# A change to a kernel

A Trainium2 kernel in Tile for eight cores. Each change is traced through the code before it is run; then its result is given, and at the end why.

## The inputs

From the reference program:

~~~python
kernel_name = 'mk_flamingo_gated_d2_seqx_r8_c36bc8'
~~~

The reference program's inputs, by name, type and shape, before any split over the cores:

~~~text
x: bfloat16 [8, 56, 128]
ctx_1024: bfloat16 [8, 1500, 128]
g_xattn: bfloat16 [2]
g_ffn: bfloat16 [2]
L0_xattn_Wq: bfloat16 [128, 128]
L0_xattn_bq: bfloat16 [128]
L0_xattn_Wk: bfloat16 [128, 128]
L0_xattn_bk: bfloat16 [128]
L0_xattn_Wv: bfloat16 [128, 128]
L0_xattn_bv: bfloat16 [128]
L0_xattn_Wo: bfloat16 [128, 128]
L0_xattn_bo: bfloat16 [128]
L0_ffn_Wr: bfloat16 [128, 8]
L0_ffn_W1: bfloat16 [8, 128, 512]
L0_ffn_b1: bfloat16 [8, 512]
L0_ffn_W2: bfloat16 [8, 512, 128]
L0_ffn_b2: bfloat16 [8, 128]
L1_xattn_Wk: bfloat16 [128, 128]
L1_xattn_Wv: bfloat16 [128, 128]
L1_xattn_bv: bfloat16 [128]
L1_xattn_Wq: bfloat16 [128, 128]
L1_xattn_bq: bfloat16 [128]
L1_xattn_Wo: bfloat16 [128, 128]
L1_xattn_bo: bfloat16 [128]
L1_ffn_w1: bfloat16 [512, 128]
L1_ffn_conv_w: bfloat16 [512, 1, 3]
L1_ffn_conv_b: bfloat16 [512]
L1_ffn_w2: bfloat16 [128, 512]
~~~

## The kernel

This version passes the check below.

~~~python
import numpy as np
import ml_dtypes
import concourse.bass as bass
import concourse.tile as tile
from concourse import mybir
F32 = mybir.dt.float32
BF = mybir.dt.bfloat16
F16 = mybir.dt.float16
ALU = mybir.AluOpType
ACT = mybir.ActivationFunctionType
AX = mybir.AxisListType
S = 56
D = 128
H = 16
E = 8
NT = 12
KT = 125
NK = 1500
EPS = 1e-5
MAGIC = 12582912.0
LNEXP = "natural_log_exp_and_others"
def input_shard_spec():
    b = ("core_a", "core_b", "hbm")
    return {"x": (b, None, None), "ctx_1024": (b, None, None)}
def kernel(tc, ins, outs):
    nc = tc.nc
    V, A, G, T = nc.vector, nc.scalar, nc.gpsimd, nc.tensor
    out = outs[0]
    p = np.arange(128)
    cb = np.zeros((128, 128 + 448), np.float32)
    cb[:, 0:128] = np.arange(128)[None, :]
    diag = np.full((128, E, S), 99.0, np.float32)
    for t in range(S):
        diag[t, :, t] = np.arange(E)
    cb[:, 128:] = diag.reshape(128, -1)
    const_b = nc.inline_tensor(cb.astype(ml_dtypes.bfloat16), "const_b")
    with (
        tc.sbuf_pool(name="w", bufs=1) as wp,
        tc.sbuf_pool(name="s", bufs=1) as sp,
        tc.psum_pool(name="pacc", bufs=1) as pacc,
        tc.psum_pool(name="pm", bufs=3, reuse_waits="tile") as pm,
    ):
        kept = {}
        sfx = [""]
        def W(name, shape, dt=BF):
            if name not in kept:
                kept[name] = wp.tile(shape, dt, name=name)
            return kept[name]
        def st(name, shape, dt=F32):
            return sp.tile(shape, dt, name=name + sfx[0])
        def mps(name, shape, dt=F32):
            return pm.tile(shape, dt, name=name, tag="m")
        psc_cm = tc.psum_pool(name="psc", bufs=2)
        psc = psc_cm.__enter__()
        sched = tc.manual_schedule()
        sched.__enter__()
        x_sb = W("x_sb", [S, D])
        ctx = W("ctx", [KT, NT, D])
        ctx_d = ins["ctx_1024"][0].rearrange("(p t) d -> p t d", t=NT)
        wq, wk, wv, wo = (W("w" + n, [D, D]) for n in "qkvo")
        cB = W("cB", [128, 576])
        dma = nc.sync.dma_start
        dma(out=x_sb[:], in_=ins["x"][0])
        dma(out=ctx[:, 0:2, :], in_=ctx_d[:, 0:2, :])
        dma(out=wk[:], in_=ins["L0_xattn_Wk"][:, :])
        dma(out=wq[:], in_=ins["L0_xattn_Wq"][:, :])
        dma(out=ctx[:, 2:6, :], in_=ctx_d[:, 2:6, :])
        dma(out=wv[:], in_=ins["L0_xattn_Wv"][:, :])
        dma(out=ctx[:, 6:12, :], in_=ctx_d[:, 6:12, :])
        dma(out=wo[:], in_=ins["L0_xattn_Wo"][:, :])
        wr = W("wr", [D, E])
        dma(out=wr[:], in_=ins["L0_ffn_Wr"][:, :])
        lwk, lwv, lwq, lwo = (W("l" + n, [D, D]) for n in ("wk", "wv", "wq", "wo"))
        f1 = W("f1", [128, 4, D])
        f2 = W("f2", [D, 512])
        cw = W("cw", [128, 4, 3])
        dma(out=f1[:], in_=ins["L1_ffn_w1"].rearrange("(p c) d -> p c d", c=4))
        dma(out=f2[:], in_=ins["L1_ffn_w2"][:, :])
        dma(out=cw[:], in_=ins["L1_ffn_conv_w"].rearrange("(p c) o k -> p c (o k)", c=4))
        for t_, k_ in ((lwk, "Wk"), (lwq, "Wq"), (lwo, "Wo"), (lwv, "Wv")):
            dma(out=t_[:], in_=ins["L1_xattn_" + k_][:, :])
        dma(out=cB[:], in_=const_b[:, :])
        w1 = W("w1", [D, E, 512])
        w2 = W("w2", [128, E, 4, D])
        w1d = ins["L0_ffn_W1"].rearrange("e d f -> d e f")
        w2d = ins["L0_ffn_W2"].rearrange("e (p c) d -> p e c d", c=4)
        for i in range(2):
            dma(out=w1[:, 4 * i:4 * i + 4], in_=w1d[:, 4 * i:4 * i + 4])
        for i in range(4):
            dma(out=w2[:, 2 * i:2 * i + 2], in_=w2d[:, 2 * i:2 * i + 2])
        row_list = [
            ("bq", "L0_xattn_bq", 128), ("gx", "g_xattn", 2), ("gf", "g_ffn", 2), ("bv", "L0_xattn_bv", 128),
            ("bo", "L0_xattn_bo", 128), ("bv1", "L1_xattn_bv", 128), ("bq1", "L1_xattn_bq", 128),
            ("bo1", "L1_xattn_bo", 128), ("cvb", "L1_ffn_conv_b", 512),
        ]
        rows = W("rows", [1, sum(n for _, _, n in row_list)])
        ro = {}
        off = 0
        for nm_, key, n in row_list:
            ro[nm_] = (off, n, key)
            off += n
        def row(nm_):
            o, n, _ = ro[nm_]
            return rows[0:1, o:o + n]
        def load_row(nm_, eng=G):
            eng.dma_start(out=row(nm_), in_=ins[ro[nm_][2]][:].unsqueeze(0))
        ones_b = W("ones_b", [128, 128])
        V.memset(ones_b[:], 1.0)
        zero_b = W("zero_b", [128, 128])
        V.memset(zero_b[:], 0.0)
        bank = pacc.tile([128, 512], F32, name="bank")
        def warm(*ns, into=bank):
            for n in ns:
                T.matmul(into[:, 256:256 + n], zero_b[:], ones_b[:, 0:1].to_broadcast([128, n]), start=True, stop=True,
                         skip_group_check=True)
        warm(*([256] * 10))
        epsc = W("epsc", [128, 1], F32)
        V.memset(epsc[:], EPS)
        ctxT = W("ctxT", [D, 1504])
        V.memset(ctxT[:, NK:1504], 0.0)
        kT = W("kT", [D, 1504])
        V.memset(kT[:, NK:1504], 0.0)
        vvX = W("vvX", [KT, NT, 272])
        onX = W("onX", [KT, 56])
        V.memset(vvX[:].bitcast(F32), 0.0)
        V.memset(onX[:], 0.0)
        V.memset(onX[:, 24:32], 1.0)
        idb_t = W("idb", [128, 128])
        G.affine_select(out=idb_t[:], in_=ones_b[:], pattern=[[-1, 128]], compare_op=ALU.is_equal,
                        fill=0.0, base=0, channel_multiplier=1)
        idb = idb_t[:]
        load_row("bq")
        hm0 = W("hm0", [128, H])
        G.affine_select(out=hm0[:], in_=ones_b[:, 0:H], pattern=[[-8, H]],
                        compare_op=ALU.is_ge, fill=0.0, base=0, channel_multiplier=1)
        hm1 = W("hm1", [128, H])
        G.affine_select(out=hm1[:], in_=hm0[:], pattern=[[8, H]],
                        compare_op=ALU.is_ge, fill=0.0, base=7, channel_multiplier=-1)
        hmask = W("hmask", [128, 8, S])
        for hh in range(2):
            G.tensor_copy(hmask[64 * hh:64 * hh + 64],
                          hm1[64 * hh:64 * hh + 64, 8 * hh:8 * hh + 8].unsqueeze(2).to_broadcast([64, 8, S]))
        for nm_ in ("gx", "gf", "bv", "bv1", "bq1", "bo"):
            load_row(nm_)
        for nm_ in ("bo1", "cvb"):
            load_row(nm_)
        idf_t = W("idf", [128, 128], F32)
        G.tensor_copy(idf_t[:], idb)
        idf = idf_t[:]
        ones_f = W("ones_f", [128, 128], F32)
        G.memset(ones_f[:], 1.0)
        b1 = W("b1", [128, 512])
        b2 = W("b2", [128, D])
        G.memset(b1[:], 0.0)
        G.memset(b2[:], 0.0)
        G.dma_start(out=b1[0:E, :], in_=ins["L0_ffn_b1"][:, :])
        G.dma_start(out=b2[0:E, :], in_=ins["L0_ffn_b2"][:, :])
        cmat = W("cmat", [128, 128])
        G.tensor_scalar(cmat[:], idb, -1.0 / D, None, ALU.add)
        oh = W("oh", [S, 128])
        G.memset(oh[:], 0.0)
        ohs = W("ohs", [S, 128])
        G.memset(ohs[:], 0.0)
        idh = W("idh", [S, S], F16)
        G.tensor_copy(idh[:], idb[0:S, 0:S])
        xqT = W("xqT", [D, 58], BF)
        G.memset(xqT[:], 0.0)
        xc3 = W("xc3", [S, 129], F32)
        G.memset(xc3[:, 128:129], float(1e-5 * np.sqrt(EPS)))
        am2 = W("am2", [S, 3], F32)
        G.memset(am2[:, 2:3], 1e-5)
        m15 = W("m15", [128, 1], F32)
        G.memset(m15[:], -1536.0)
        p15 = W("p15", [128, 1], F32)
        G.memset(p15[:], 1536.0)
        cvb = W("cvb_r", [1, 4, 128])
        G.tensor_copy(cvb[:], row("cvb").rearrange("o (p c) -> o c p", c=4))
        A.preload_act_table_set(LNEXP)
        def rstd(name, src, scale):
            l = st(name + "_ln", [S, 1])
            A.activation(l[:], src, ACT.Ln, bias=epsc[0:S], scale=scale)
            r = st(name + "_r", [S, 1])
            A.activation(r[:], l[:], ACT.Exp, scale=-0.5)
            return r
        def stats(name, ap):
            b6 = st(name + "_b6", [S, 6])
            V.bn_stats(b6[:], ap)
            mv = st(name + "_mv", [S, 2])
            V.bn_aggr(mv[:], b6[:])
            return mv
        CK = [(0, 2), (2, 4), (6, 4), (10, 2)]
        def ctx_t(c):
            t0, n = CK[c]
            cps = mps("ctxT_ps", [128, 4, 128], BF)
            for j in range(n):
                T.transpose(cps[:, j, 0:KT], ctx[:, t0 + j, :], idb[0:KT, 0:KT])
            return cps
        def ctx_ev(c, cps, cp):
            t0, n = CK[c]
            cp(ctxT[:, KT * t0:KT * (t0 + n)].rearrange("p (j k) -> p j k", j=n), cps[:, 0:n, 0:KT])
        def k_proj(c):
            t0, n = CK[c]
            kps = mps("k_ps", [128, 500])
            T.matmul(kps[:, 0:KT * n], wk[:], ctxT[:, KT * t0:KT * (t0 + n)], start=True, stop=True)
            return kps
        def k_ev(c, kps, cp):
            t0, n = CK[c]
            cp(kT[:, KT * t0:KT * (t0 + n)], kps[:, 0:KT * n])
        def v_proj(c):
            t0, n = CK[c]
            vps = mps("v_ps", [128, 4, 128])
            for j in range(n):
                t = t0 + j
                T.matmul(vps[:, j, :], ctxT[:, KT * t:KT * t + 128], wv[:], start=True, stop=True)
            dst = vvX[:, t0:t0 + n, 0:256].rearrange("p t (w y) -> p t w y", y=32)[:, :, :, 0:16]
            V.tensor_copy(dst, vps[0:KT, 0:n, :].rearrange("p t (w y) -> p t w y", y=16))
        mv = stats("l1", x_sb[:])
        r0 = rstd("l1", mv[:, 1:2], 1.0)
        cps = ctx_t(0)
        ctx_ev(0, cps, A.copy)
        warm(256, 256, 128)
        xh = st("xh", [S, D], BF)
        V.tensor_scalar_sub(xh[:], x_sb[:], mv[:, 0:1])
        Dr0 = st("Dr0", [S, S], BF)
        V.tensor_scalar_mul(Dr0[:], idb[0:S, 0:S], r0[:])
        xhT_ps = mps("xhT_ps", [128, S])
        T.matmul(xhT_ps[:], xh[:], Dr0[:], start=True, stop=True)
        kps = k_proj(0)
        k_ev(0, kps, A.copy)
        xhT = st("xhT", [D, S], BF)
        V.tensor_copy(xhT[:], xhT_ps[:])
        qT_ps = mps("qT_ps", [128, S])
        T.matmul(qT_ps[:], row("bq"), ones_b[0:1, 0:S], start=True, stop=False)
        T.matmul(qT_ps[:], wq[:], xhT[:], start=False, stop=True)
        qblk = st("qblk", [D, 8, S], BF)
        V.tensor_tensor(qblk[:], qT_ps[:].unsqueeze(1).to_broadcast([D, 8, S]), hmask[:], op=ALU.mult)
        cps = ctx_t(1)
        ctx_ev(1, cps, A.copy)
        cps = ctx_t(2)
        ctx_ev(2, cps, V.tensor_copy)
        sc_t = {}
        pT_t = {}
        acc = bank[:, 0:2 * S].rearrange("p (w s) -> p w s", w=2)
        den = bank[:, 2 * S:3 * S]
        SC0 = float(1.0 / np.sqrt(8.0))
        def scores(t):
            sc = psc.tile([128, 2, 512], F32, name="sc", tag="sc")
            n = KT if t == 1 else 128
            for hh in range(2):
                T.matmul(sc[0:n, hh, 0:448], kT[64 * hh:64 * hh + 64, KT * t:KT * t + n], qblk[64 * hh:64 * hh + 64],
                         start=True, stop=True, tile_position=(64 * hh, 0))
            sc_t[t] = sc
        def expo(t, split=False):
            pT = wp.tile([KT, H * S], BF, name="pT", tag="pT", bufs=5)
            if split:
                for hh in range(2):
                    A.activation(pT[:, 448 * hh:448 * hh + 448], sc_t[t][0:KT, hh, 0:448], ACT.Exp, scale=SC0)
            else:
                A.activation(pT[:].rearrange("p (a b) -> p a b", a=2), sc_t[t][0:KT, :, 0:448], ACT.Exp, scale=SC0)
            pT_t[t] = pT
        def pv(t):
            pT = pT_t[t]
            for g in range(2):
                for j in range(4):
                    h = 4 * j + 2 * g
                    T.matmul(acc[32 * j:32 * j + 32], vvX[:, t, 64 * j + 16 * g:64 * j + 16 * g + 32],
                             pT[:, S * h:S * h + 2 * S], start=(t == 0 and g == 0), stop=(t == NT - 1 and g == 1),
                             tile_position=(0, 32 * j), skip_group_check=True)
            for i in range(4):
                for j in range(4):
                    h = 4 * j + i
                    T.matmul(den[32 * j:32 * j + 32], onX[:, 24 - 8 * i:56 - 8 * i], pT[:, S * h:S * h + S],
                             start=False, stop=(t == NT - 1 and i == 3), tile_position=(0, 32 * j),
                             skip_group_check=True)
        scores(0)
        expo(0)
        kps = k_proj(1)
        k_ev(1, kps, V.tensor_copy)
        scores(1)
        expo(1)
        v_proj(0)
        cps = ctx_t(3)
        ctx_ev(3, cps, V.tensor_copy)
        def f0():
            kps = k_proj(2)
            k_ev(2, kps, V.tensor_copy)
        def f0b():
            v_proj(1)
        def f1_():
            kps = k_proj(3)
            k_ev(3, kps, V.tensor_copy)
        def f1b():
            v_proj(2)
        def f1c():
            v_proj(3)
            V.tensor_scalar(ajunk[:], f1[:].rearrange("p c d -> p (c d)"), 0.0, None, ALU.max, ALU.add,
                            accum_out=asum[:, 0:1])
            V.tensor_scalar(ajunk[:], f2[:], 0.0, None, ALU.max, ALU.add, accum_out=asum[:, 1:2])
        ajunk = W("ajunk", [128, 512])
        asum = W("asum", [128, 2], F32)
        tg = W("tg", [128, 4], F32)
        bc2 = W("bc2", [128, 3])
        bvb = W("bvb", [128, 2, S])
        woX = W("woX", [D, 2, 256])
        par = W("par", [128, 2], F32)
        wst = W("wst", [D, 6], F32)
        wst2 = W("wst2", [D, 2], F32)
        def f2_():
            ws_ps = mps("ws_ps", [128, 2])
            for i in range(2):
                for c in range(4):
                    lw = f1[:, c, :] if i == 0 else f2[:, 128 * c:128 * c + 128]
                    T.matmul(ws_ps[:, i:i + 1], lw, ones_b[:, 0:1], start=(c == 0), stop=(c == 3))
            V.scalar_tensor_tensor(asum[:], asum[:], 2.0, ws_ps[:], ALU.mult, ALU.subtract)
        def f2b():
            tg_ps = mps("tg_ps", [128, 4])
            o = ro["gx"][0]
            T.matmul(tg_ps[:], ones_b[0:1, :], rows[0:1, o:o + 4], start=True, stop=True)
            A.activation(tg[:], tg_ps[:], ACT.Exp, scale=2.0)
            bc2_ps = mps("bc2_ps", [128, 3])
            for i, n_ in enumerate(("bv", "bv1", "bq1")):
                T.matmul(bc2_ps[:, i:i + 1], row(n_), ones_b[0:1, 0:1], start=True, stop=True)
            V.tensor_copy(bc2[:], bc2_ps[:])
            V.tensor_scalar_add(tg[:], tg[:], 1.0)
            V.tensor_copy(bvb[:], bc2[:, 0:2].unsqueeze(2).to_broadcast([128, 2, S]))
            V.reciprocal(tg[:], tg[:])
            V.bn_stats(wst[:], wo[:])
            V.tensor_scalar(tg[:], tg[:], -2.0, 1.0, ALU.mult, ALU.add)
            V.bn_aggr(wst2[:], wst[:])
            V.tensor_reduce(par[:], hm1[:].rearrange("p (a b) -> p b a", b=2), AX.X, ALU.add)
            for i in range(2):
                G.tensor_scalar(woX[:, i, 0:128], wo[:], par[:, i:i + 1], None, ALU.mult)
            for i in range(2):
                G.tensor_scalar(woX[:, i, 128:256], wo[:], wst2[:, 0:1], par[:, i:i + 1], ALU.subtract, ALU.mult)
        am = W("am", [128, 2], F32)
        ws = W("ws", [128, 2], F32)
        xr = W("xr", [S, 2, D], F32)
        wrc = W("wrc", [D, E], F32)
        def f3_():
            c0_ps = mps("c0_ps", [S, 128])
            T.matmul(c0_ps[:], bvb[:, 0, :], wo[:], start=True, stop=False)
            T.matmul(c0_ps[:], ones_b[0:1, 0:S], row("bo"), start=False, stop=True)
            wrs_ps = mps("wrs_ps", [128, E])
            T.matmul(wrs_ps[:], ones_b[:], wr[:], start=True, stop=True)
            V.scalar_tensor_tensor(xr[:, 0, :], c0_ps[:], tg[0:S, 0:1], x_sb[:], ALU.mult, ALU.add)
            V.scalar_tensor_tensor(wrc[:], wrs_ps[:], -1.0 / D, wr[:], ALU.mult, ALU.add)
        def f3b():
            am_ps = mps("am_ps", [128, 2])
            T.matmul(am_ps[:], ones_f[:], asum[:], start=True, stop=True)
            V.tensor_scalar(am[:], am_ps[:], 1.0 / 65536.0, 1e-5, ALU.mult, ALU.max)
            V.reciprocal(ws[:], am[:])
        t1a, t1b, t1 = (W("t1" + n, [128, 512]) for n in ("a", "b", ""))
        t2a, t2b, t2 = (W("t2" + n, [128, 512]) for n in ("a", "b", ""))
        cwf = W("cwf", [128, 4, 3], F32)
        tks = [W("tk%d" % k, [128, 4, D]) for k in range(3)]
        f1v = f1[:].rearrange("p c d -> p (c d)")
        def tap(k):
            G.tensor_tensor(tks[k][:], t1[:].rearrange("p (c d) -> p c d", c=4),
                            cwf[:, :, k:k + 1].to_broadcast([128, 4, D]), op=ALU.mult)
        xrT = W("xrT", [D, S], F32)
        bqk = W("bqk", [D, S])
        fsc = W("fsc", [128, 1], F32)
        def f4_():
            xrT_ps = mps("xrT_ps", [128, S])
            T.transpose(xrT_ps[:], xr[:, 0, :], idf[0:S, 0:S])
            V.tensor_copy(xrT[:], xrT_ps[:])
            xmv = stats("xr", xr[:, 0, :])
            V.tensor_scalar_sub(xr[:, 1, :], xr[:, 0, :], xmv[:, 0:1])
        for n, fs in enumerate(((f0, f0b), (f1_, f1b), (f1c, f2b), (f2_,), (f3_,))):
            scores(2 * n + 2)
            expo(2 * n + 2)
            for f in fs:
                f()
            scores(2 * n + 3)
            expo(2 * n + 3)
            if n == 4:
                f3b()
                f4_()
            pv(2 * n)
            pv(2 * n + 1)
        pv(10)
        pv(11)
        psc_cm.__exit__(None, None, None)
        pt_cm = tc.psum_pool(name="pt", bufs=4, reuse_waits="tile")
        pt = pt_cm.__enter__()
        def tps(name, shape, dt=F32):
            return pt.tile(shape, dt, name=name, tag="t")
        flag = []
        tot = W("tot", [1, 1], mybir.dt.int32)
        xo = W("xo", [S, D])
        def neg_max_row(name, mx3, n):
            mx = st(name + "_m", [n, 1], BF)
            V.tensor_reduce(mx[:], mx3[:], AX.X, ALU.max)
            r_ps = bank[0:1, 384:384 + n]
            T.matmul(r_ps, mx[:], idb[0:n, 0:n], start=True, stop=True)
            r = st(name, [1, n], BF)
            V.tensor_scalar_mul(r[:], r_ps, -1.0)
            return r[:]
        Mb = W("Mb", [D, D])
        Mc = W("Mc", [D, D])
        lwoT = W("lwoT", [D, 256])
        Nb = W("Nb", [D, 256])
        c1 = W("c1", [S, D], F32)
        def tail(safe):
            if not safe:
                G.tensor_scalar(t2a[:], f2[:], ws[:, 1:2], 0.5, ALU.mult, ALU.is_gt)
            rec = st("rec", [128, S])
            V.reciprocal(rec[:], den)
            if not safe:
                cl0 = st("cl0", [128, S])
                ok0 = st("ok0", [128, S], BF)
            nm = st("nm", [128, 2, S], BF)
            V.tensor_tensor(nm[:], acc, rec[:].unsqueeze(1).to_broadcast([128, 2, S]), op=ALU.mult)
            if not safe:
                V.tensor_scalar(t1a[:], f1v, ws[:, 0:1], 0.5, ALU.mult, ALU.is_gt)
            wps = {}
            def w1k_t(k):
                wps[k] = mps("w1k_ps", [128, 4, 128], BF)
                for c in range(4):
                    T.transpose(wps[k][:, c, :], tks[k][:, c, :], idb)
            def w1k_build(k):
                w1k_t(k)
                V.tensor_copy(w1k[:, k], wps[k][:])
            w1k = W("w1k", [D, 3, 4, 128])
            if not safe:
                M_ps = mps("M_ps", [128, 128])
                T.matmul(M_ps[:], lwq[:], lwk[:], start=True, stop=True)
                A.copy(Mb[:], M_ps[:])
                woT_ps = mps("woT_ps", [128, 256])
                T.matmul(woT_ps[:, 0:128], lwo[:], idb, start=True, stop=True)
                T.matmul(woT_ps[:, 128:256], lwo[:], cmat[:], start=True, stop=True)
                wt = tps("wt", [128, 512])
                warm(256, 256, 256, into=wt)
                A.copy(lwoT[:], woT_ps[:])
                Mc_ps = mps("Mc_ps", [128, 128])
                T.matmul(Mc_ps[:], cmat[:], Mb[:], start=True, stop=True)
                A.copy(Mc[:], Mc_ps[:])
                N_ps = mps("N_ps", [128, 256])
                T.matmul(N_ps[:], lwv[:], lwoT[:], start=True, stop=True)
                A.activation(Nb[:], N_ps[:], ACT.Copy, scale=tg[:, 1:2])
                warm(128, into=wt)
            x1T_ps = tps("x1T_ps", [128, S])
            for i in range(2):
                T.matmul(x1T_ps[:], woX[:, i, 0:128], nm[:, i], start=(i == 0), stop=(i == 1))
            x1_ps = tps("x1_ps", [S, 128])
            for i in range(2):
                T.matmul(x1_ps[:], nm[:, i], woX[:, i, 128:256], start=(i == 0), stop=(i == 1))
            if not safe:
                warm(256, 256, into=wt)
            x1T = st("x1T", [D, S])
            V.scalar_tensor_tensor(x1T[:], x1T_ps[:], tg[:, 0:1], xrT[:], ALU.mult, ALU.add)
            xc1 = st("xc1", [S, D])
            V.scalar_tensor_tensor(xc1[:], x1_ps[:], tg[0:S, 0:1], xr[:, 1, :], ALU.mult, ALU.add)
            rl_ps = tps("rl_ps", [S, E])
            T.matmul(rl_ps[:], x1T[:], wrc[:], start=True, stop=True)
            if not safe:
                c1_ps = tps("c1_ps", [S, 128])
                T.matmul(c1_ps[:], bvb[:, 1, :], lwoT[:, 0:128], start=True, stop=False)
                T.matmul(c1_ps[:], ones_b[0:1, 0:S], row("bo1"), start=False, stop=True)
                bqk_ps = mps("bqk_ps", [128, 1])
                T.matmul(bqk_ps[:], lwk[:], bc2[:, 2:3], start=True, stop=True)
            warm(*([256] * 6))
            sq = st("sq", [S, D])
            ss1 = st("ss1", [S, 1])
            A.activation(sq[:], xc1[:], ACT.Square, accum_out=ss1[:])
            r1 = rstd("l2", ss1[:], 1.0 / D)
            m8 = st("m8", [S, 8])
            V.max(m8[:], rl_ps[:])
            ix = st("ix", [S, 8], mybir.dt.uint32)
            V.max_index(ix[:], m8[:], rl_ps[:])
            z0 = st("z0", [S, E])
            V.tensor_scalar_sub(z0[:], rl_ps[:], m8[:, 0:1])
            ixf = st("ixf", [S, 1])
            V.tensor_copy(ixf[:], ix[:, 0:1])
            xh1 = st("xh1", [S, D], BF)
            A.activation(xh1[:], xc1[:], ACT.Copy, scale=r1[:])
            ex = st("ex", [S, E])
            esum = st("esum", [S, 1])
            A.activation(ex[:], z0[:], ACT.Exp, scale=r1[:], accum_out=esum[:])
            A.preload_act_table(ACT.Gelu)
            G.tensor_scalar(oh[:, 0:E], cB[0:S, 0:E], ixf[:], None, ALU.is_equal)
            B1 = st("B1", [S, E, S], BF)
            xm_ps = [tps("xm_ps%d" % g, [128, 4, S]) for g in range(2)]
            xm = st("xm", [D, E, S], BF)
            for g in range(2):
                V.tensor_scalar(B1[:, 4 * g:4 * g + 4].rearrange("p e t -> p (e t)"), cB[0:S, 128 + 224 * g:352 + 224 * g],
                                ixf[:], None, ALU.is_equal)
                T.matmul(xm_ps[g][:], xh1[:], B1[:, 4 * g:4 * g + 4], start=True, stop=True)
            if not safe:
                V.tensor_scalar(t1b[:], f1v, ws[:, 0:1], -0.5, ALU.mult, ALU.is_lt)
                V.tensor_copy(bqk[:], bqk_ps[:].to_broadcast([D, S]))
                G.tensor_tensor(t1[:], t1a[:], t1b[:], op=ALU.subtract)
                G.tensor_scalar(cwf[:], cw[:], am[:, 0:1], 1.0 / 127.0, ALU.mult, ALU.mult)
            oT_ps = tps("oT_ps", [128, S])
            T.matmul(oT_ps[:], oh[:], idb[0:S, 0:S], start=True, stop=True)
            x2T_ps = mps("x2T_ps", [128, S])
            T.matmul(x2T_ps[:], idf, x1T[:], start=True, stop=False)
            warm(*([256] * 2))
            oT = st("oT", [128, 2, S], BF)
            sr = st("sr", [S, 1])
            srB = st("srB", [S, 128], BF)
            V.tensor_copy(xm[:, 0:4], xm_ps[0][:])
            V.reciprocal(sr[:], esum[:])
            V.tensor_copy(xm[:, 4:8], xm_ps[1][:])
            V.tensor_copy(oT[:, 0, :], oT_ps[:])
            V.tensor_scalar(srB[:], ones_b[0:S, :], sr[:], tg[0:S, 2:3], ALU.mult, ALU.mult)
            G.tensor_scalar(ohs[:, 0:E], oh[:, 0:E], sr[:], tg[0:S, 2:3], ALU.mult, ALU.mult)
            if not safe:
                for k in range(3):
                    tap(k)
                G.tensor_tensor(fsc[:], am[:, 1:2], tg[:, 3:4], op=ALU.mult)
                G.tensor_scalar(t2b[:], f2[:], ws[:, 1:2], -0.5, ALU.mult, ALU.is_lt)
                G.tensor_scalar(cl0[:], rec[:], 1e-25, 1e25, ALU.max, ALU.min)
                G.tensor_tensor(cl0[:], cl0[:], rec[:], op=ALU.subtract)
                G.tensor_scalar(ok0[:], cl0[:], 0.0, None, ALU.is_equal)
                G.tensor_tensor(t2[:], t2a[:], t2b[:], op=ALU.subtract)
            w1v = w1[:].rearrange("d e (p c) -> d e c p", c=4)
            b1v = b1[:].rearrange("e (p c) -> e c p", c=4)
            mk = st("mk", [128, E, S], BF)
            hg = st("hg", [128, 4, S], BF)
            hm = st("hm", [128, 4, E, S], BF)
            h_ps = {}
            def w1_mm(c):
                h_ps[c] = tps("h_ps", [128, S])
                for e in range(E):
                    T.matmul(h_ps[c][:], w1v[:, e, c, :], xm[:, e, :], start=(e == 0), stop=False)
                T.matmul(h_ps[c][:], b1v[:, c, :], oT[:, 0, :], start=False, stop=True)
                A.activation(hg[:, c, :], h_ps[c][:], ACT.Gelu)
            w1_mm(0)
            mk_ps = [mps("mk_ps%d" % g, [128, 4, S]) for g in range(2)]
            for g in range(2):
                T.matmul(mk_ps[g][:], srB[:], B1[:, 4 * g:4 * g + 4], start=True, stop=True)
            V.tensor_copy(mk[:, 0:4], mk_ps[0][:])
            A.copy(mk[:, 4:8], mk_ps[1][:])
            w1_mm(1)
            if not safe:
                A.activation(c1[:], c1_ps[:], ACT.Copy, scale=tg[0:S, 1:2])
            w1_mm(2)
            def w2_hm(c):
                V.tensor_tensor(hm[:, c], hg[:, c, :].unsqueeze(1).to_broadcast([128, E, S]), mk[:], op=ALU.mult)
            def w2_mm(c):
                for e in range(E):
                    T.matmul(x2T_ps[:], w2[:, e, c, :], hm[:, c, e, :], start=False, stop=(c == 3 and e == E - 1))
            w2_hm(0)
            w2_hm(1)
            w1_mm(3)
            oT1_ps = tps("oT1_ps", [128, S])
            T.matmul(oT1_ps[:], ohs[:], idb[0:S, 0:S], start=True, stop=True)
            A.copy(oT[:, 1, :], oT1_ps[:])
            A.preload_act_table_set(LNEXP)
            w2_hm(2)
            w2_hm(3)
            w2_mm(0)
            w2_mm(1)
            T.matmul(x2T_ps[:], b2[:], oT[:, 1, :], start=False, stop=False)
            w2_mm(2)
            w2_mm(3)
            s1 = [] if safe else [tps("s1_%d" % g, [128, 4, S]) for g in range(3)]
            def s1_pre(g):
                for j in range(4):
                    t = 4 * g + j
                    T.matmul(s1[g][:, j, :], ctxT[:, KT * t:KT * t + 128], bqk[:], start=(j == 0), stop=False,
                             skip_group_check=True)
            x2Tb = st("x2Tb", [D, S], BF)
            V.tensor_copy(x2Tb[:], x2T_ps[:])
            x2T = st("x2T", [D, S])
            V.tensor_copy(x2T[:], x2T_ps[:])
            xcT_ps = tps("xcT_ps", [128, S])
            x2_ps = mps("x2_ps", [S, 128])
            T.matmul(xcT_ps[:], cmat[:], x2Tb[:], start=True, stop=True)
            q1_ps = mps("q1_ps", [128, S])
            T.matmul(q1_ps[:], Mc[:], x2Tb[:], start=True, stop=True)
            T.transpose(x2_ps[:], x2T[:], idf)
            sqT = st("sqT", [D, S], BF)
            A.activation(sqT[:], xcT_ps[:], ACT.Square)
            if not safe:
                s1_pre(0)
                w1k_t(0)
            ss2_ps = tps("ss2_ps", [128, S])
            T.matmul(ss2_ps[:], ones_b[:], sqT[:], start=True, stop=True)
            if not safe:
                s1_pre(1)
                s1_pre(2)
                w1k_t(1)
            warm(256, 256)
            lnT = st("lnT", [D, S])
            A.activation(lnT[:], ss2_ps[:], ACT.Ln, bias=epsc[:], scale=1.0 / D)
            r2b = st("r2b", [D, S])
            A.activation(r2b[:], lnT[:], ACT.Exp, scale=-0.5)
            x2r = st("x2r", [S, 2, D])
            V.tensor_tensor(x2r[:, 0, :], x2_ps[:], c1[:], op=ALU.add)
            b6 = st("x2r_b6", [S, 6])
            V.bn_stats(b6[:], x2r[:, 0, :])
            if not safe:
                V.tensor_copy(w1k[:, 0], wps[0][:])
            qT1 = st("qT1", [D, S], BF)
            V.tensor_tensor(qT1[:], q1_ps[:], r2b[:], op=ALU.mult)
            mv2b = st("x2r_mv", [S, 2])
            V.bn_aggr(mv2b[:], b6[:])
            V.tensor_scalar_sub(x2r[:, 1, :], x2r[:, 0, :], mv2b[:, 0:1])
            p1 = st("p1", [KT, NT, S], BF)
            if safe:
                mx1 = st("mx1", [S, 3])
                for c in range(3):
                    m_ps = tps("m1_ps", [S, 500])
                    T.matmul(m_ps[:], bqk[:], ctxT[:, 500 * c:500 * c + 500], start=True, stop=False)
                    T.matmul(m_ps[:], qT1[:], ctxT[:, 500 * c:500 * c + 500], start=False, stop=True)
                    V.tensor_reduce(mx1[:, c:c + 1], m_ps[:], AX.X, ALU.max)
                nr1 = neg_max_row("nr1", mx1, S)
                for g in range(3):
                    s1.append(tps("s1_%d" % g, [128, 4, S]))
                    s1_pre(g)
            for g in range(3):
                for j in range(4):
                    t = 4 * g + j
                    T.matmul(s1[g][:, j, :], ctxT[:, KT * t:KT * t + 128], qT1[:], start=False, stop=not safe,
                             skip_group_check=True)
                    if safe:
                        T.matmul(s1[g][:, j, :], ones_b[0:1, :], nr1, start=False, stop=True, skip_group_check=True)
                A.activation(p1[:, 4 * g:4 * g + 4, :], s1[g][0:KT], ACT.Exp, scale=float(1.0 / np.sqrt(128.0)))
            if not safe:
                V.tensor_copy(w1k[:, 1], wps[1][:])
                w1k_build(2)
            u_ps = bank[:, 192:192 + S]
            d_ps = mps("d_ps", [S, 1])
            for t in range(NT):
                T.matmul(u_ps, ctx[:, t, :], p1[:, t, :], start=(t == 0), stop=(t == NT - 1))
            for t in range(NT):
                T.matmul(d_ps[:], p1[:, t, :], ones_b[0:KT, 0:1], start=(t == 0), stop=(t == NT - 1))
            ub = st("ub", [D, S], BF)
            V.tensor_copy(ub[:], u_ps)
            y_ps = tps("y_ps", [S, 256])
            T.matmul(y_ps[:], ub[:], Nb[:], start=True, stop=True)
            rd = st("rd", [S, 1])
            V.reciprocal(rd[:], d_ps[:])
            if not safe:
                cl1 = st("cl1", [S, 1])
                G.tensor_scalar(cl1[:], rd[:], 1e-25, 1e25, ALU.max, ALU.min)
                ok1 = st("ok1", [S, 1], BF)
                G.tensor_tensor(cl1[:], cl1[:], rd[:], op=ALU.subtract)
                G.tensor_scalar(ok1[:], cl1[:], 0.0, None, ALU.is_equal)
                cnt_ps = mps("cnt_ps", [S, 1])
                T.matmul(cnt_ps[:], ok0[:], ones_b[:, 0:1], start=True, stop=True)
                cnt = st("cnt", [S, 1], BF)
            w2T = W("w2T", [128, 4, D])
            f_ps = [tps("f_ps%d" % hh, [S, 256]) for hh in range(2)]
            for hh in range(2):
                T.matmul(f_ps[hh][:], ones_b[0:1, 0:S], cvb[:, 2 * hh:2 * hh + 2].rearrange("o c p -> o (c p)"),
                         start=True, stop=False)
            V.scalar_tensor_tensor(xc3[:, 0:128], y_ps[:, 128:256], rd[:], x2r[:, 1, :], ALU.mult, ALU.add)
            warm(*([256] * 5))
            if not safe:
                w2ps = mps("w2T_ps", [128, 4, 128], BF)
                for c in range(4):
                    T.transpose(w2ps[:, c, :], t2[:].rearrange("p (a c) -> p a c", c=4)[:, :, c], idb)
            amx = st("amx", [S, 1])
            V.tensor_reduce(amx[:], xc3[:], AX.X, ALU.max, apply_absolute_value=True)
            if not safe:
                V.tensor_copy(cnt[:], cnt_ps[:])
            ss3 = st("ss3", [S, 1])
            A.activation(sq[:], xc3[:, 0:128], ACT.Square, accum_out=ss3[:])
            r3 = rstd("l4", ss3[:], 1.0 / D)
            ic3 = st("ic3", [S, 1])
            V.reciprocal(ic3[:], amx[:])
            Da = st("Da", [S, S])
            V.tensor_scalar(Da[:], idb[0:S, 0:S], amx[:], None, ALU.mult)
            q0 = st("q0", [S, D])
            V.tensor_scalar(q0[:], xc3[:, 0:128], ic3[:], 127.0, ALU.mult, ALU.mult)
            q1b = st("q1b", [S, D], BF)
            V.tensor_scalar(q1b[:], q0[:], MAGIC, -MAGIC, ALU.add, ALU.add)
            Dq = st("Dq", [S, S], BF)
            A.activation(Dq[:], Da[:], ACT.Copy, scale=r3[:])
            A.preload_act_table(ACT.Silu)
            if not safe:
                tot_ps = mps("tot_ps", [1, 1])
                T.matmul(tot_ps[:], cnt[:], ones_b[0:S, 0:1], start=True, stop=False)
                T.matmul(tot_ps[:], ok1[:], ones_b[0:S, 0:1], start=False, stop=True)
                V.tensor_copy(tot[:], tot_ps[:])
            xq_ps = mps("xq_ps", [128, S])
            T.matmul(xq_ps[:], q1b[:], Dq[:], start=True, stop=True)
            V.tensor_copy(xqT[:, 1:57], xq_ps[:])
            sl = st("sl", [S, 512])
            for hh in range(2):
                for k in range(3):
                    T.matmul(f_ps[hh][:], xqT[:, k:k + S], w1k[:, k, 2 * hh:2 * hh + 2].rearrange("d c p -> d (c p)"),
                             start=False, stop=(k == 2))
                A.activation(sl[:, 256 * hh:256 * hh + 256], f_ps[hh][:], ACT.Silu)
            x3 = st("x3", [S, D])
            if not safe:
                V.tensor_copy(w2T[:], w2ps[:])
            V.scalar_tensor_tensor(x3[:], y_ps[:, 0:128], rd[:], x2r[:, 0, :], ALU.mult, ALU.add)
            if not safe:
                flag.append(nc.values_load(tot[0:1, 0:1], min_val=0, max_val=128 * S + S))
            warm(*([256] * 4))
            for hh in range(2):
                V.tensor_reduce(am2[:, hh:hh + 1], sl[:, 256 * hh:256 * hh + 256], AX.X, ALU.max, apply_absolute_value=True)
            cc4 = st("cc4", [S, 1])
            am2j = st("am2j", [S, 3])
            V.tensor_scalar(am2j[:], am2[:], 1.0 / 127.0, None, ALU.mult, ALU.max, accum_out=cc4[:])
            ic4 = st("ic4", [S, 1])
            V.reciprocal(ic4[:], cc4[:])
            q2 = st("q2", [S, 4, 128], F16)
            q2T = st("q2T", [128, 4, S], BF)
            V.tensor_scalar(q2[:, 0:2].rearrange("s c p -> s (c p)"), sl[:, 0:256], ic4[:], 1536.0, ALU.mult, ALU.add)
            V.tensor_scalar(q2[:, 2], sl[:, 256:384], ic4[:], 1536.0, ALU.mult, ALU.add)
            A.activation(q2[:, 3], sl[:, 384:512], ACT.Identity, bias=p15[0:S], scale=ic4[:])
            q2T_ps = [mps("q2T_ps%d" % hh, [128, 2, S], F16) for hh in range(2)]
            for hh in range(2):
                for c in range(2):
                    T.transpose(q2T_ps[hh][:, c, :], q2[:, 2 * hh + c, :], idh[:])
            A.activation(q2T[:, 0:2], q2T_ps[0][:], ACT.Identity, bias=m15[:])
            V.tensor_scalar_add(q2T[:, 2:4], q2T_ps[1][:], -1536.0)
            osc = st("osc", [S, 1])
            V.tensor_scalar_mul(osc[:], cc4[:], fsc[0:S])
            y2_ps = tps("y2_ps", [S, 128])
            for c in range(4):
                T.matmul(y2_ps[:], q2T[:, c, :], w2T[:, c, :], start=(c == 0), stop=(c == 3))
            V.scalar_tensor_tensor(xo[:], y2_ps[:], osc[:], x3[:], ALU.mult, ALU.add)
        tail(False)
        def shifted_attention():
            nr = st("nr0", [1, 2, 8, S], BF)
            for g in range(8):
                r = 64 * (g // 4)
                jj = 2 * (g % 4)
                mx = st("mx0_%d" % g, [112, 3])
                for c in range(3):
                    m_ps = tps("m0_ps", [112, 500])
                    T.matmul(m_ps[:], qblk[r:r + 64, jj:jj + 2, :].rearrange("p a s -> p (a s)"),
                             kT[r:r + 64, 500 * c:500 * c + 500], start=True, stop=True, tile_position=(r, 0))
                    V.tensor_reduce(mx[:, c:c + 1], m_ps[:], AX.X, ALU.max)
                row_ = neg_max_row("nr0_%d" % g, mx, 112)
                V.tensor_copy(nr[:, g // 4, jj:jj + 2, :].rearrange("p a s -> p (a s)"), row_)
            for t in range(NT):
                pT = wp.tile([KT, H * S], BF, name="pT", tag="pT", bufs=5)
                for hh in range(2):
                    sc = tps("scs", [128, 448])
                    T.matmul(sc[:], kT[64 * hh:64 * hh + 64, KT * t:KT * t + 128], qblk[64 * hh:64 * hh + 64],
                             start=True, stop=False, tile_position=(64 * hh, 0))
                    T.matmul(sc[:], ones_b[0:1, :], nr[:, hh].rearrange("p a s -> p (a s)"), start=False, stop=True)
                    A.activation(pT[:, 448 * hh:448 * hh + 448], sc[0:KT], ACT.Exp, scale=SC0)
                pT_t[t] = pT
                pv(t)
        with tc.If(flag[0] < 128 * S + S):
            sfx[0] = "_s"
            A.preload_act_table_set(LNEXP)
            shifted_attention()
            tail(True)
        pt_cm.__exit__(None, None, None)
        sched.__exit__(None, None, None)
        every = W("every", [S // 2, 8, 2, D])
        with tc.collective(replica_groups=[list(range(8))], shared_outs=[every[:]], sems=1) as cc:
            (recv,) = cc.sems
            cc.remote_dma_broadcast_einops(every[:], xo[:], remote_sem=recv, repeat="R (p a) f -> S p R a f", sizes={"a": 2})
            cc.wait_inc(recv, 16, acquire=[every[:]])
        nc.sync.dma_start(out=out.rearrange("b (p a) d -> p b a d", a=2), in_=every[:])
~~~

## The check

Each version is built for the chip and then run in the instruction-level simulator with its race detector on. The run must end, and the outputs must be finite and agree with the reference within bounds. A version can fail by a data race, a semaphore race, a deadlock, NaN or inf, wrong values, a read of memory that it has not written, or a refusal by the build. The simulator fills memory that was never written with NaN and refuses most reads of bytes that still belong to an earlier tile. Tile gives a tile its slot at its first write; tiles of one tag take their slots in the order in which the code first writes them, while other ready work may be reordered; a deadlock over slots is found when the kernel is built.

## Change 1, to the kernel above

~~~diff
--- before.py
+++ after.py
@@ -451,6 +451,8 @@
             V.scalar_tensor_tensor(x1T[:], x1T_ps[:], tg[:, 0:1], xrT[:], ALU.mult, ALU.add)
             xc1 = st("xc1", [S, D])
             V.scalar_tensor_tensor(xc1[:], x1_ps[:], tg[0:S, 0:1], xr[:, 1, :], ALU.mult, ALU.add)
+            if not safe:
+                V.tensor_scalar(t1b[:], f1v, ws[:, 0:1], -0.5, ALU.mult, ALU.is_lt)
             rl_ps = tps("rl_ps", [S, E])
             T.matmul(rl_ps[:], x1T[:], wrc[:], start=True, stop=True)
             if not safe:
@@ -472,8 +474,6 @@
             V.tensor_scalar_sub(z0[:], rl_ps[:], m8[:, 0:1])
             ixf = st("ixf", [S, 1])
             V.tensor_copy(ixf[:], ix[:, 0:1])
-            xh1 = st("xh1", [S, D], BF)
-            A.activation(xh1[:], xc1[:], ACT.Copy, scale=r1[:])
             ex = st("ex", [S, E])
             esum = st("esum", [S, 1])
             A.activation(ex[:], z0[:], ACT.Exp, scale=r1[:], accum_out=esum[:])
@@ -482,14 +482,15 @@
             B1 = st("B1", [S, E, S], BF)
             xm_ps = [tps("xm_ps%d" % g, [128, 4, S]) for g in range(2)]
             xm = st("xm", [D, E, S], BF)
+            xh1 = st("xh1", [S, D], BF)
             for g in range(2):
                 V.tensor_scalar(B1[:, 4 * g:4 * g + 4].rearrange("p e t -> p (e t)"), cB[0:S, 128 + 224 * g:352 + 224 * g],
                                 ixf[:], None, ALU.is_equal)
+                if g == 0:
+                    V.tensor_scalar_mul(xh1[:], xc1[:], r1[:])
                 T.matmul(xm_ps[g][:], xh1[:], B1[:, 4 * g:4 * g + 4], start=True, stop=True)
             if not safe:
-                V.tensor_scalar(t1b[:], f1v, ws[:, 0:1], -0.5, ALU.mult, ALU.is_lt)
                 V.tensor_copy(bqk[:], bqk_ps[:].to_broadcast([D, S]))
-                G.tensor_tensor(t1[:], t1a[:], t1b[:], op=ALU.subtract)
                 G.tensor_scalar(cwf[:], cw[:], am[:, 0:1], 1.0 / 127.0, ALU.mult, ALU.mult)
             oT_ps = tps("oT_ps", [128, S])
             T.matmul(oT_ps[:], oh[:], idb[0:S, 0:S], start=True, stop=True)
@@ -499,17 +500,17 @@
             oT = st("oT", [128, 2, S], BF)
             sr = st("sr", [S, 1])
             srB = st("srB", [S, 128], BF)
+            V.reciprocal(sr[:], esum[:])
             V.tensor_copy(xm[:, 0:4], xm_ps[0][:])
-            V.reciprocal(sr[:], esum[:])
             V.tensor_copy(xm[:, 4:8], xm_ps[1][:])
             V.tensor_copy(oT[:, 0, :], oT_ps[:])
-            V.tensor_scalar(srB[:], ones_b[0:S, :], sr[:], tg[0:S, 2:3], ALU.mult, ALU.mult)
+            G.tensor_scalar(srB[:], ones_b[0:S, :], sr[:], tg[0:S, 2:3], ALU.mult, ALU.mult)
             G.tensor_scalar(ohs[:, 0:E], oh[:, 0:E], sr[:], tg[0:S, 2:3], ALU.mult, ALU.mult)
             if not safe:
+                G.tensor_tensor(t1[:], t1a[:], t1b[:], op=ALU.subtract)
                 for k in range(3):
                     tap(k)
                 G.tensor_tensor(fsc[:], am[:, 1:2], tg[:, 3:4], op=ALU.mult)
-                G.tensor_scalar(t2b[:], f2[:], ws[:, 1:2], -0.5, ALU.mult, ALU.is_lt)
                 G.tensor_scalar(cl0[:], rec[:], 1e-25, 1e25, ALU.max, ALU.min)
                 G.tensor_tensor(cl0[:], cl0[:], rec[:], op=ALU.subtract)
                 G.tensor_scalar(ok0[:], cl0[:], 0.0, None, ALU.is_equal)
@@ -520,18 +521,19 @@
             hg = st("hg", [128, 4, S], BF)
             hm = st("hm", [128, 4, E, S], BF)
             h_ps = {}
+            mk_ps = [mps("mk_ps%d" % g, [128, 4, S]) for g in range(2)]
             def w1_mm(c):
                 h_ps[c] = tps("h_ps", [128, S])
                 for e in range(E):
+                    if c == 0 and e == 4:
+                        for g in range(2):
+                            T.matmul(mk_ps[g][:], srB[:], B1[:, 4 * g:4 * g + 4], start=True, stop=True)
+                        A.copy(mk[:, 4:8], mk_ps[1][:])
                     T.matmul(h_ps[c][:], w1v[:, e, c, :], xm[:, e, :], start=(e == 0), stop=False)
                 T.matmul(h_ps[c][:], b1v[:, c, :], oT[:, 0, :], start=False, stop=True)
                 A.activation(hg[:, c, :], h_ps[c][:], ACT.Gelu)
             w1_mm(0)
-            mk_ps = [mps("mk_ps%d" % g, [128, 4, S]) for g in range(2)]
-            for g in range(2):
-                T.matmul(mk_ps[g][:], srB[:], B1[:, 4 * g:4 * g + 4], start=True, stop=True)
             V.tensor_copy(mk[:, 0:4], mk_ps[0][:])
-            A.copy(mk[:, 4:8], mk_ps[1][:])
             w1_mm(1)
             if not safe:
                 A.activation(c1[:], c1_ps[:], ACT.Copy, scale=tg[0:S, 1:2])
@@ -565,6 +567,8 @@
             V.tensor_copy(x2Tb[:], x2T_ps[:])
             x2T = st("x2T", [D, S])
             V.tensor_copy(x2T[:], x2T_ps[:])
+            if not safe:
+                V.tensor_scalar(t2b[:], f2[:], ws[:, 1:2], -0.5, ALU.mult, ALU.is_lt)
             xcT_ps = tps("xcT_ps", [128, S])
             x2_ps = mps("x2_ps", [S, 128])
             T.matmul(xcT_ps[:], cmat[:], x2Tb[:], start=True, stop=True)
~~~

### Trace

1. The diff, hunk by hunk.
   - Hunk 1 adds, under `if not safe:`, a VectorE write of `t1b` from `f1v` and `ws[:, 0:1]`, right after `xc1`.
   - Hunk 2 removes the ScalarE `xh1` copy.
   - Hunk 3 allocates `xh1` later and writes it with `V.tensor_scalar_mul(xh1[:], xc1[:], r1[:])` inside the loop over `g`, at `g == 0`. It also removes the old `t1b` line and the old `t1` subtract.
   - Hunk 4 puts `V.reciprocal(sr[:], esum[:])` before the first `xm` copy, moves `srB` to GpSimd, puts the `t1` subtract before the taps, and removes the GpSimd line that wrote `t2b`.
   - Hunk 5 creates the `mk_ps` tiles (tag "m") before `w1_mm`, and issues their matmuls and the ScalarE copy of `mk[:, 4:8]` inside `w1_mm(0)` at `e == 4`.
   - Hunk 6 adds a VectorE write of `t2b` after the `x2T` copy.

2. `t1b` (hunk 1). Is each operand written before it? `f1` is filled by a DMA in the opening section, and `ws` by `V.reciprocal(ws[:], am[:])` in `f3b`, called at n == 4, before `tail(False)`. The instruction has one SBUF tensor input, a [128, 1] float32 pointer scalar and a bf16 output, which is an ordinary VectorE form. The reader `G.tensor_tensor(t1[:], t1a[:], t1b[:], ...)` now stands in hunk 4, later in the text, and Tile draws the cross-engine wait from the write-then-read. `t1a` is written further up by VectorE. The three `tap(k)` calls read `t1` after the subtract and `cwf` after `G.tensor_scalar(cwf[:], ...)`. Order kept.

3. `xh1` (hunks 2 and 3). First trip, g = 0: `B1[:, 0:4]` is written, then `xh1`, then the matmul into `xm_ps[0]` reads both. Second trip, g = 1: `B1[:, 4:8]` is written and the matmul into `xm_ps[1]` reads the same `xh1`. `r1` comes from `rstd("l2", ...)` on ScalarE and `xc1` from VectorE, both earlier. The type is [56, 128] bf16 as before, and the scalar is [56, 1] float32. `xh1` has a writer before its first reader in both trips.

4. `sr`, `srB` (hunk 4). `esum` is the accumulator output of the `ex` activation, issued earlier on ScalarE. That activation needs only `z0` and `r1`, so VectorE waiting for it ahead of the `xm` copies closes no cycle. `srB` on GpSimd reads `ones_b`, `sr` and `tg`, all in SBUF. The Trainium skill page on GPSIMD says that engine cannot access PSUM, and no operand here is there. `ohs` follows with the same `sr`. Neither waits on a later GpSimd instruction.

5. `mk_ps` (hunk 5). Could the two tiles of tag "m" be stuck inside `w1_mm(0)`? The pool has bufs=3. Before them the tag's latest tiles include `N_ps` (read by the `Nb` activation) and `bqk_ps` (read by `V.tensor_copy(bqk[:], ...)`), both readers earlier in the text. At e = 0..3 the matmuls read `xm[:, 0:4]`; at e = 4 both mask matmuls run, needing `srB` from GpSimd and `B1` from VectorE; then e = 4..7 read `xm[:, 4:8]`. The ScalarE copy of `mk_ps[1]` precedes the Gelu of c = 0 and waits only for the mask matmul. For c = 1, 2, 3 the `c == 0` test is false, so the matmuls are issued once. `mk_ps[0]` is copied by VectorE after `w1_mm(0)`; `w2_hm(0)` reads `mk` after both halves. The mask matmuls write their own tiles, so they do not disturb the open accumulation in `h_ps[0]`. No cycle appears.

6. Tag "t", bufs=4, around the same place. `c1_ps` stays live until the ScalarE copy after `w1_mm(1)`. With `xm_ps0`, `xm_ps1` and `oT_ps` that makes four; `h_ps[0]` takes a slot once `xm_ps0` is copied, and that copy waits only on its matmul, `sr` and earlier VectorE work. `h_ps[1]` and `h_ps[2]` take the slots of `xm_ps1` and `oT_ps`, `h_ps[3]` waits for a ScalarE reader that is already issued. The moved reciprocal does not depend on any of these slots.

7. `t2b` (hunks 4 and 6). Who writes it before its reader? The readers and writers in the passing code are `G.tensor_scalar(t2b[:], f2[:], ws[:, 1:2], -0.5, ALU.mult, ALU.is_lt)`, then after the `ok0` lines `G.tensor_tensor(t2[:], t2a[:], t2b[:], op=ALU.subtract)`. Hunk 4 deletes the first. Is the subtract also moved? Hunk 4 ends at old line 515, the `ok0` line, and hunk 5 starts at old line 520 with `hg`. Old lines 516 to 519 are the `t2` subtract, `w1v`, `b1v` and `mk`, so the subtract is untouched and stays ahead of `w1_mm`.

8. The new writer of `t2b` is the VectorE line in hunk 6. It stands after `V.tensor_copy(x2T[:], x2T_ps[:])`, behind all four `w1_mm` and `w2_mm` calls. Is there any other write under the name `t2b`? The tile is made with `W("t2" + n, [128, 512])` in pool `wp`; no memset, no DMA and no other instruction names it. `tail(True)` skips the write as well, and it would run later in any case.

9. Could dependency tracking reverse the pair? Tile records a dependency from the order in which the code makes the accesses. The subtract reads first and the `tensor_scalar` writes second, so the edge is a write-after-read: the write waits for the read. The `manual_schedule` block keeps the printed order only within each engine. GpSimd therefore reads 128 x 512 bf16 elements of `t2b` that nothing has written, on every schedule. A tile gets its slot at its first write, so at the read `t2b` does not yet own bytes at all. Downstream, `t2` feeds the `w2T_ps` transposes and `w2T`, hence `y2_ps` and `xo`, so NaN would follow were the read to go through.

10. Weighing. Steps 2 to 6 close: each moved read has a written source and no slot cycle appears. Step 9 stands and is certain: the `t2` subtract reads `t2b` ahead of its only write. The unwritten read comes before any NaN in the output, so the forecast is a read of memory never written, met at that GpSimd subtract, either when the tile is resolved or when the simulator reaches it.

Verdict before the run: it reads memory that it has not written, or goes out of bounds (chance of passing: 2 in 100).

### Result

The version read memory that it had not written, or went out of bounds.

~~~text
concourse.bass_interp.WorkerFailure: Worker process crashed during simulation: 1 (exit code 1), 2 (exit code 1), 3 (exit code 1), 4 (exit code 1), 5 (exit code 1), 6 (exit code 1), 7 (exit code 1), 8 (exit code 1)
Worker 1 raised RuntimeError: Attempt to read data for sbuf tensor t2b_308 (id: 76) accessed memory that's uninitialized
(The other workers' errors are in this exception's `raised`, and on stderr.)
~~~

## Trying a fix

Step 9 already found this: worker 1's `t2b_308` (id 76) is the `t2b` tile read by GpSimd's `t2` subtract. The subtract must follow the relocated VectorE write. Moving it, rather than the write, keeps the change's late comparison and still precedes the `w2T_ps` transposes.

~~~diff
--- before.py
+++ after.py
@@ -515,5 +515,4 @@
                 G.tensor_tensor(cl0[:], cl0[:], rec[:], op=ALU.subtract)
                 G.tensor_scalar(ok0[:], cl0[:], 0.0, None, ALU.is_equal)
-                G.tensor_tensor(t2[:], t2a[:], t2b[:], op=ALU.subtract)
             w1v = w1[:].rearrange("d e (p c) -> d e c p", c=4)
             b1v = b1[:].rearrange("e (p c) -> e c p", c=4)
@@ -570,4 +569,5 @@
             if not safe:
                 V.tensor_scalar(t2b[:], f2[:], ws[:, 1:2], -0.5, ALU.mult, ALU.is_lt)
+                G.tensor_tensor(t2[:], t2a[:], t2b[:], op=ALU.subtract)
             xcT_ps = tps("xcT_ps", [128, S])
             x2_ps = mps("x2_ps", [S, 128])
~~~

Both operands of the subtract are now written before it, and its only readers, the four `w2T_ps` transposes, come later. GpSimd's next work, `cl1`, needs nothing circular. No tile or PSUM slot is added, and the other moved pairs keep write before read. The remaining risk is a fault in the rescheduled mask matmuls that the first error hid; the slot order there shows none. Chance of passing: 95 in 100.

The patched version passed the check.

The run confirms that the patched version passes, though it was not run on a chip. The patch cures the fault: the subtract now reads `t2b` after its write. It gives up the subtract's early place on GpSimd ahead of `w1_mm(0)`. The VectorE write could instead go before the subtract's old place, but that would take back hunk 6 of the change. The change's other hunks passed only together, so none is proven alone.

## Why change 1 failed

The deciding rule is in the check: a read needs an earlier write. Tile takes dependencies in program order, so it cannot supply a write that the code issues later. In the passing kernel the GpSimd write directly before the `cl0` lines protected the same subtract.

A chip would be harmed too: the subtract would take stale SBUF bytes. The code settles this path; no chip run was made.

The trace in hindsight. The forecast was right. Steps 7 to 9 decided it, and they hold.

Step 7 placed the subtract by line numbers from the hunk headers, and the run bears that out. The patched version passed with all the other moves in place, which settles the doubts about slots.

To carry over. When a diff moves the write of a tile to a later place, on the same engine or another, find every reader of that name, including lines outside the hunks, and check that each still has an earlier write of the bytes it reads.
